# A change to a kernel

A Trainium2 kernel in raw Bass for eight cores. Each change is traced through the code before it is run; then its result is given, and at the end why.

## The inputs

From the reference program:

~~~python
kernel_name = 'mk_adaln_d1_jaxref_1024_7e81a6'
def setup_inputs(seed: int = 0):
    np.random.seed(seed)
    _w = jnp.asarray
    def _L0_attn_setup():
        import jax, jax.numpy as jnp
        import numpy as np
        K_HEADS = 16
        key = jax.random.key(seed)
        k1, k2 = jax.random.split(key)
        z = jax.random.normal(k1, (2, 2048, 1024), dtype=jnp.float32)
        W_qkv = jax.random.normal(k2, (3072, 1024), dtype=jnp.float32) * (1.0 / np.sqrt(1024))
        return {'z': z, 'W_qkv': W_qkv}
    _L0_attn_in = _L0_attn_setup()
    def _L0_ffn_setup():
        import jax, jax.numpy as jnp
        import numpy as np
        HIDDEN = 1024
        INNER = 4096
        def _weight_quant(w):
            scale = 1.0 / jnp.clip(jnp.mean(jnp.abs(w)), 1e-05)
            wq = jnp.clip(jnp.round(w * scale), -1.0, 1.0) / scale
            return w + jax.lax.stop_gradient(wq - w)
        def _act_quant(x):
            scale = 127.0 / jnp.clip(jnp.max(jnp.abs(x), axis=-1, keepdims=True), 1e-05)
            xq = jnp.clip(jnp.round(x * scale), -128.0, 127.0) / scale
            return x + jax.lax.stop_gradient(xq - x)
        def _bitlinear(x, w):
            return jnp.einsum('bsi,oi->bso', _act_quant(x), _weight_quant(w))
        key = jax.random.key(seed)
        k0, k1, k2, k3 = jax.random.split(key, 4)
        x = jax.random.normal(k0, (4, 2048, HIDDEN), dtype=jnp.float32)
        w_gate = jax.random.normal(k1, (INNER, HIDDEN), dtype=jnp.float32) / np.sqrt(HIDDEN)
        w_up = jax.random.normal(k2, (INNER, HIDDEN), dtype=jnp.float32) / np.sqrt(HIDDEN)
        w_down = jax.random.normal(k3, (HIDDEN, INNER), dtype=jnp.float32) / np.sqrt(INNER)
        return {'x': x, 'w_gate': w_gate, 'w_up': w_up, 'w_down': w_down}
    _L0_ffn_in = _L0_ffn_setup()
    _L0_c = _w((lambda *s: np.random.randn(*s).astype(np.float32) * 0.05)(8, 1024))
    _L0_wmod = _w((lambda *s: np.random.randn(*s).astype(np.float32) * 0.05)(1024, 6 * 1024) * (1024 ** -0.5))
    _d = {
        "L0_attn_z": _L0_attn_in["z"],
        "L0_attn_W_qkv": _L0_attn_in["W_qkv"],
        "L0_ffn_w_gate": _L0_ffn_in["w_gate"],
        "L0_ffn_w_up": _L0_ffn_in["w_up"],
        "L0_ffn_w_down": _L0_ffn_in["w_down"],
        "L0_c": _L0_c,
        "L0_wmod": _L0_wmod,
    }
    _x0 = _d["L0_attn_z"]
    _d["L0_attn_z"] = jax.random.normal(jax.random.fold_in(jax.random.key(seed), 1), (8, 2048, 1024), dtype=_x0.dtype)
    del _x0
    return _d
~~~

## The kernel

This version passes the check below. Parts that the changes do not touch are left out, as marked.

~~~python
import numpy as np
import concourse.bass as bass
import concourse.mybir as mybir
from collections import defaultdict, deque, namedtuple
from concourse.bass_utils import run_bass_kernel_spmd
F32 = mybir.dt.float32
BF16 = mybir.dt.bfloat16
I32 = mybir.dt.int32
FP8 = mybir.dt.float8e4
AF = mybir.ActivationFunctionType
ALU = mybir.AluOpType
AX = mybir.AxisListType.X
D, T, NH, DH, NI = 1024, 2048, 16, 64, 4096
NP = NH // 2
NDB = D // 128
RND = 1.5 * 2.0 ** 23
EPS = 1e-5
ROOT = float(127 << 22)
TOP = 320.0
# ... lines 20 to 27 stand in the diff
        self.slots = []
        self.jobs = []
        self.jid = {}
        self.proj = defaultdict(list)
        self.av = defaultdict(list)
        self.rest = defaultdict(list)
# ... lines 34 to 47 left out
    def job(self, kind, a, b, c, n, cost, bank):
        j = len(self.jobs)
        self.jobs.append(Job(kind, a, b, c, n, cost, *self.bank(bank)))
        self.jid[(kind, a, b, c)] = j
        if kind == "qk":
# ... lines 53 to 70 stand in the diff
        scaled, meaned = set(), set()
        def put(kind, a, b, c, first=False):
            n, cost = size[kind]
            (queue.appendleft if first else queue.append)((kind, a, b, c, n, cost))
            st["due"] += n * cost
        def run(slot, budget):
            used = 0.0
            while used < budget:
# ... lines 79 to 86 left out
                J = self.jobs[j]
                i0 = st["at"]
# ... lines 89 to 92 left out
                self.proj[slot].append((j, i0, st["at"]))
                if st["at"] == J.n:
# ... lines 95 to 97 left out
                    if J.kind == "sc":
                        scaled.add(J.a)
# ... lines 100 to 102 left out
        bg.append(("sum", 0, 0))
        bg.extend(("mod", 0, k) for k in range(24, 48))
        bg.append(("sum", 1, 0))
# ... lines 106 to 108 left out
        bg.append(("sum", 2, 0))
# ... lines 110 to 114 left out
        def part(slot, kind, m, k):
            if kind == "scale":
# ... lines 117 to 126 left out
            self.parts[slot].append((kind, m, k))
            return True
        def tick(slot, step, start):
            quiet = not rest and step > rest_end[0] + 1
            for _ in range(len(later)):
# ... lines 132 to 134 left out
                else:
                    later.append((when, what, last))
# ... lines 137 to 139 left out
            if bgs["credit"] and bg and bgs["under"] < 4 and not held[bgs["n"] % 4]:
# ... lines 141 to 149 left out
                if kind != "sum":
                    self.loads[slot].append((kind, m, k))
                ps = {"mean": ["mean"], "tern": ["p1", "p2"], "mod": ["mod"],
                      "sum": ["sum", "scale"] if m != 1 else ["sum", "vb", "scale"]}[kind]
                for i, p in enumerate(ps):
                    later.append((step + bgs["ahead"] + 3 * i, (p, m, k), i == len(ps) - 1))
        def queue_group(c, q):
            todo = [(c, 0, q + 1)] if q < 3 else []
            if c + 1 == NP:
                todo = [(c, 0, n) for n in ((1, 2), (3,), (), ())[q]]
            else:
# ... lines 161 to 166 stand in the diff
                if norm:
                    put("nm", *norm)
                norm = t
            for i, t in enumerate(more):
                put("v", *t, 0)
                if norm and i == 0:
                    put("nm", *norm)
                    norm = None
            if norm:
                put("nm", *norm)
        side, qside, ready, x2 = deque(), deque(), set(), set()
        def ln_stage(slot):
# ... lines 179 to 181 left out
            if name == "scale3":
                ready.add(g)
            if name:
                self.ln[slot].append((g, name))
        def qn_stage(slot):
# ... lines 187 to 189 left out
            if name:
                self.qn[slot].append((g, name))
# ... lines 192 to 219 left out
        while avs:
            s, slot = step, ("s", step)
            self.slots.append(slot)
# ... lines 223 to 302 left out
class View:
# ... lines 304 to 306 left out
    def wait_ge(self, sem, count):
        if self.seen.get(sem.name, 0) < count:
            self.eng.wait_ge(sem, count)
            self.seen[sem.name] = count
def build_nc():
    nc = bass.Bass("TRN2", target_bir_lowering=False)
    plan = Plan()
    def din(name, shape, dt=F32):
        return nc.dram_tensor(name, shape, dt, kind="ExternalInput").ap()
    x_d = din("x", [T, D])
    xT_d = din("xT", [D, T])
# ... lines 318 to 329 left out
    x2_d = nc.dram_tensor("x2d", [4 * NP * 128, 512], F32, kind="Internal").ap()
    td_d = nc.dram_tensor("td", [128, 32768], FP8, kind="Internal").ap()
    out_d = nc.dram_tensor("outT", [D, T], F32, kind="ExternalOutput").ap()
    base = -(-nc.sbuf_base // 32) * 32
    KB = 1024
    def at(name, kb, shape, dt):
        return nc.alloc_sbuf_tensor_at(name, shape, dt, offset=base + int(kb * KB))[:]
# ... lines 337 to 341 left out
    modv = at("modv", 1.53125, [128, 48], F32)
    avec = at("avec", 1.71875, [128, 8], F32)
# ... lines 344 to 349 left out
    rstd = at("rstd", 2.6875, [128, 48], F32)
# ... lines 351 to 353 left out
    m1 = at("m1", 2.5625, [128, 16], F32)
    sc1 = at("sc1", 2.625, [128, 8], F32)
    sc2 = at("sc2", 2.65625, [128, 8], F32)
    o = 3
    tg = at("tg", o, [128, 32768], FP8)
# ... lines 359 to 364 stand in the diff
    mjunk = at("mjunk", o + 60, [128, 1024], F32)
    o = 67
    hA = at("hA", o, [128, NDB * T], BF16)
    o = 99
    Vt = [at("Vt%d" % i, o + 8 * i, [128, 32 * 128], BF16) for i in range(3)]
    Kz = [[at("Kz%d%d" % (i, h), o + 24 + 8 * i + 4 * h, [128, T], BF16) for h in range(2)]
# ... lines 371 to 419 left out
    def bankS(i):
        return psS[:, i * 512:(i + 1) * 512]
    def bankP(i):
        if i > 1:
            return (psA, psD)[i - 2]
        return psP[:, i * 512:(i + 1) * 512]
    def bc3(ap2, rep):
        return ap2.unsqueeze(1).broadcast_to([128, rep, ap2.shape[1]])
# ... lines 428 to 433 stand in the diff
    d_const, d_const2, d_c = sem("d_const"), sem("d_const2"), sem("d_c")
    d_x = [sem("d_x%d" % i) for i in range(16)]
    d_wm = [sem("d_wm%d" % i) for i in range(16)]
    d_wqk = [sem("d_wqk%d" % i) for i in range(2)]
    d_wv = sem("d_wv")
    d_stg = [sem("d_stg%d" % i) for i in range(4)]
    d_td = [sem("d_td%d" % i) for i in range(2)]
    d_xr = [sem("d_xr%d" % i) for i in range(2)]
    d_x2 = [sem("d_x2_%d" % i) for i in range(2)]
    d_x2n = sem("d_x2n")
    d_dt = [sem("d_dt%d" % i) for i in range(4)]
    d_xo = [sem("d_xo%d" % i) for i in range(3)]
    d_out = [sem("d_out%d" % i) for i in range(3)]
    pe_turn, pe_proj, pe_score, pe_av = sem("pe_turn"), sem("pe_proj"), sem("pe_score"), sem("pe_av")
# ... lines 448 to 458 stand in the diff
    sum_done, scale_done = sem("sum_done"), sem("scale_done")
    ln_r, ln_max, lam_done, dg_done, hq_done = sem("ln_r"), sem("ln_max"), sem("lam_done"), sem("dg_done"), sem("hq_done")
    v_ty, v_gup, v_mab, v_comb, v_dg2, v_s2, v_vq, v_ot = (
        sem("v_ty"), sem("v_gup"), sem("v_mab"), sem("v_comb"), sem("v_dg2"), sem("v_s2"),
        sem("v_vq"), sem("v_ot"))
    own_g = sem("own_g")
    fills, x_normp, q_done, p1_done, xo_done = (
        sem("fills"), sem("x_normp"), sem("q_done"), sem("p1_done"), sem("xo_done"))
    cent, aff, siz = sem("cent"), sem("aff"), sem("siz")
    stg_free = [sem("stg_free%d" % i) for i in range(4)]
    jobs, jid = plan.jobs, plan.jid
    def k_ready(c, n):
        J = jobs[jid[("qk", c, 1, n)]]
        return out[J.bank], J.use
    def v_ready(c, u):
        J = jobs[jid[("v", c // 2, u, 0)]]
# ... lines 475 to 477 left out
    def wm_count(k):
        return 16 * sum(wm_slot(i) == wm_slot(k) for i in range(k + 1))
    def wm_before(k):
        return max([i + 1 for i in range(k) if wm_slot(i) == wm_slot(k)], default=0)
    steps = plan.slots
# ... lines 483 to 500 stand in the diff
                                       xin[t][:, db * 128:(db + 1) * 128], ident)
                ins.then_inc(pe_turn, 1)
        def take(b, use):
            if use > 1:
                pe.wait_ge(out[b], use - 1)
        def proj(j, i0, i1):
            J = jobs[j]
            bank = bankP(J.bank)
            if J.kind == "qk":
                c, w, n = J.a, J.b, J.c
                if i0 == 0:
# ... lines 512 to 514 left out
                for i in range(i0, i1):
                    ins = te.matmul(bank, wt[:, (w * 8 + i) * 128:(w * 8 + i + 1) * 128],
                                    hA[:, i * T + n * 512:i * T + (n + 1) * 512],
                                    start=(i == 0), stop=(i == 7))
            elif J.kind == "nm":
# ... lines 520 to 523 left out
            elif J.kind == "v":
                p, u = J.a, J.b
                if i0 == 0:
                    pe.wait_ge(d_wv, 16 * (p + 1))
                    take(J.bank, J.use)
                for i in range(i0, i1):
                    k, db = i // 8, i % 8
                    kt = 2 * u + k
                    ins = te.matmul(bank[:, k * 256:(k + 1) * 256],
                                    hA[:, db * T + kt * 128:db * T + (kt + 1) * 128],
                                    wv[:, db * 256:(db + 1) * 256],
                                    start=(db == 0), stop=(db == 7))
# ... lines 536 to 540 left out
            if i1 == J.n:
                ins.then_inc(pe_proj, 1)
        def scores(s):
# ... lines 544 to 549 left out
            pe.wait_ge(q_done, 4 * c + q + 1)
            for hd in range(2):
                ins = te.matmul(bankS(2 * b + hd), Kz[c % 2][hd][:, kt * 128:(kt + 1) * 128],
# ... lines 553 to 599 left out
        def quant(g, stage):
# ... lines 601 to 607 left out
            elif stage == "spread":
                take(*plan.use[("qspread", g)])
                pe.wait_ge(v_dg2, g + 1)
                for k in range(4):
                    ins = te.matmul(bankP(1)[:, k * 128:(k + 1) * 128], onesf,
                                    dg2[:, k * 128:(k + 1) * 128], start=True, stop=True)
                ins.then_inc(pe_qS, 1)
        def between(slot):
# ... lines 616 to 619 left out
            for piece in plan.proj[slot]:
                proj(*piece)
        def gate_up(g):
# ... lines 623 to 625 left out
            for i in range(16):
# ... lines 627 to 633 left out
                for o_ in range(2):
                    for db in range(8):
                        w = ((2 * i + o_) * 8 + db) * 128
                        ins = te.matmul(bankS(b)[:, o_ * 256:(o_ + 1) * 256], tg[:, w:w + 128],
                                        hq[g % 2][:, db * 256:(db + 1) * 256],
                                        start=(db == 0), stop=(db == 7))
# ... lines 640 to 642 left out
                for o_ in range(2):
                    for db in range(8):
                        w = ((2 * i + o_) * 8 + db) * 128
                        ins = te.matmul(bankS(2 + b)[:, o_ * 256:(o_ + 1) * 256], tu[:, w:w + 128],
                                        hq[g % 2][:, db * 256:(db + 1) * 256],
                                        start=(db == 0), stop=(db == 7))
                ins.then_inc(pe_up, 1)
                between(("A", g, i))
        def down(g):
            gqb = gq[g % 2]
            for dp in range(4):
# ... lines 654 to 659 left out
                for k in range(2):
# ... lines 661 to 670 left out
                        if oc == 31:
                            ins.then_inc(pe_down, 1)
                        if oc == 15 and g < 7:
                            between(("C", g, 4 * dp + 2 * k))
                    if g < 7:
# ... lines 676 to 696 stand in the diff
            s = slot[1]
            if s < LAST:
                for piece in plan.proj[("g", s)]:
                    proj(*piece)
                scores(s)
            for a in plan.av[slot]:
                weigh(a)
            for piece in plan.proj[slot]:
                proj(*piece)
# ... lines 706 to 722 left out
    def scalar_program():
        act, se = View(nc.scalar), nc.scalar
        def spread_out(x):
            var4 = bass.AP(bnm.tensor, 1, [[8, 128], [2, 4]])
            act.wait_ge(x_var, x + 1)
# ... lines 728 to 739 stand in the diff
                sq = plan.sqi[(J.a, J.b, J.c)]
                act.wait_ge(pe_proj, j + 1)
                if sq >= 2:
                    before = [k for k, i in plan.sqi.items() if i == sq - 2][0]
                    act.wait_ge(pe_proj, jid[("nm",) + before] + 1)
                se.activation(sqn[sq % 2], bankP(J.bank), AF.Square).then_inc(act_sq, 1)
        def squared(slot):
            for j, i0, i1 in plan.proj[slot]:
                if i1 == jobs[j].n:
                    squares(j)
        def norm2(g, stage):
            wide = g < 2
            j = int(stage[-1]) if stage[-1].isdigit() else 0
            if stage[:4] == "cast":
# ... lines 754 to 757 left out
                elif g:
                    act.wait_ge(lam_done, g)
                se.activation(lb[b], x2n[:, j * 512:(j + 1) * 512], AF.Copy)
                se.activation(lq[b], x2n[:, j * 512:(j + 1) * 512], AF.Square).then_inc(act_cast, 1)
            elif stage == "root":
                act.wait_ge(out[0], plan.use[("stat0", g)][1])
                se.activation(lvr, lvr, AF.Sqrt, bias=cst[:, 0:1]).then_inc(act_root, 1)
            elif stage[:6] == "affine" and not wide:
                act.wait_ge(cent, 4 * g + j + 1)
                act.wait_ge(vb_done, 1)
                for c in (2 * j, 2 * j + 1):
                    sl = x2n[:, c * 256:(c + 1) * 256]
                    ins = se.activation(sl, sl, AF.Identity, scale=bvec[:, c:c + 1],
                                        bias=modv[:, 24 + c:25 + c])
                ins.then_inc(aff, 1)
            elif stage[:4] == "size" and not wide:
# ... lines 774 to 778 left out
                se.activation(where[j], x2n[:, j * 512:(j + 1) * 512], AF.Abs).then_inc(siz, 1)
        def quant(g, stage):
            if stage[0] == "q":
                i = int(stage[1:])
                act.wait_ge(v_vq, 16 * g + i + 1)
                se.activation(vq[i % 2], vq[i % 2], AF.Identity, bias=cst[:, 1:2]).then_inc(act_off, 1)
                act.wait_ge(act_off, 16 * g + i + 1)
                se.activation(gq[g % 2][:, i * 1024:i * 1024 + 512], vq[i % 2], AF.Identity,
                              bias=cst[:, 2:3]).then_inc(act_gq, 1)
        def between(slot):
# ... lines 789 to 792 left out
            for kind, m, k in plan.parts[slot]:
                if kind == "p2" and (slot[0] != "s" or slot[1] >= LAST):
# ... lines 795 to 798 left out
                    dst = tdo[k % 2] if m == 2 else (tg, tu)[m][:, k * 1024:(k + 1) * 1024]
                    se.activation(dst, stg[b], AF.Identity, bias=cst[:, 2:3],
                                  saturate=False).then_inc(stg_free[b], 1)
        def gate_up(g):
            def size_of(i):
                act.wait_ge(v_gup, 16 * g + i + 1)
                se.activation(sg[i % 3], gup[g % 2][:, i * 512:(i + 1) * 512],
                              AF.Abs).then_inc(act_abs, 1)
            for i in range(16):
                act.wait_ge(v_ty, 16 * g + i + 1)
                se.activation(sg[i % 3], sg[i % 3], AF.Silu).then_inc(act_silu, 1)
                if i:
                    size_of(i - 1)
                between(("A", g, i))
            size_of(15)
        se.dma_start(out=cst, in_=cst_d).then_inc(d_const, 16)
        se.dma_start(out=ident, in_=identf_d).then_inc(d_const, 16)
# ... lines 816 to 837 stand in the diff
                squared(("g", s))
                act.wait_ge(pe_score, s + 1)
                if s >= NPT:
                    act.wait_ge(pe_av, s - NPT + 1)
                se.activation(PT[s % NPT], psS[:, (s % 2) * 1024:(s % 2 + 1) * 1024], AF.Exp,
                              scale=0.125).then_inc(act_exp, 1)
            squared(slot)
# ... lines 845 to 859 left out
    def vector_program():
        dve, ve = View(nc.vector), nc.vector
# ... lines 862 to 867 left out
        def mod_dot(k):
            dve.wait_ge(d_wm[wm_slot(k)], wm_count(k))
            dve.wait_ge(silu_c, 1)
            dve.wait_ge(mod_done, k)
            ve.scalar_tensor_tensor(mjunk, wm[wm_slot(k)], 1.0, cB, ALU.mult, ALU.mult,
                                    accum_out=modv[:, k:k + 1]).then_inc(mod_done, 1)
        def gate_vec(dst, col, done):
            src = modv[:, col:col + 8]
            tq, uq = gtmp[:, 0:8], gtmp[:, 8:16]
            dve.wait_ge(mod_done, col + 8)
            ve.tensor_scalar(tq, src, 0.25, None, ALU.max)
            ve.tensor_scalar(uq, src, -0.25, None, ALU.min)
            then(ve.tensor_scalar(dst, src, 0.0, None, ALU.is_ge))
# ... lines 881 to 883 left out
            then(ve.tensor_mul(dst, dst, tq))
            wait_own()
            ve.tensor_add(dst, dst, uq).then_inc(done, 1)
        def stats(n):
            for i in range(4):
                xs = xin[n * 4 + i]
                dve.wait_ge(d_x[n * 4 + i], 16)
                ve.bn_stats(bns[:, i * 12:i * 12 + 6], xs[:, 0:512])
                then(ve.bn_stats(bns[:, i * 12 + 6:i * 12 + 12], xs[:, 512:1024]))
                wait_own()
                if n and i == 0:
                    dve.wait_ge(x_sd, n)
                ins = ve.bn_aggr(bnm[:, 2 * i:2 * i + 2], bns[:, i * 12:i * 12 + 12])
            ins.then_inc(x_var, 1)
            mu4 = bass.AP(bnm.tensor, 0, [[8, 128], [2, 4]])
            r = rstd[:, 12 * n:12 * n + 12]
            dve.wait_ge(x_var, n + 1)
            dve.wait_ge(x_sd, n + 1)
            then(ve.reciprocal(r[:, 4:8], r[:, 0:4]))
            wait_own()
            ve.scalar_tensor_tensor(r[:, 8:12], mu4, -1.0, r[:, 4:8], ALU.mult,
                                    ALU.mult).then_inc(x_stat, 1)
        def take_out(j):
            J = jobs[j]
            bank = bankP(J.bank)
            if J.kind == "qk":
                c, w, n = J.a, J.b, J.c
                if w:
                    dst = [Kz[c % 2][h][half(h), n * 512:(n + 1) * 512] for h in range(2)]
                    behind = (c - 2) * 64 + 63
                else:
                    dst = [Qz[(4 * c + n) % 3][h][half(h), :] for h in range(2)]
                    behind = (4 * c + n - 3) * 16 + 15
                dve.wait_ge(act_sq, plan.sqi[(c, w, n)] + 1)
                if behind >= 0:
                    dve.wait_ge(pe_score, behind + 1)
                dve.wait_ge(fills, 8)
                ve.tensor_copy(dst[0], bank[half(0), :])
                ve.tensor_copy(dst[1], bank[half(1), :]).then_inc(out[J.bank], 1)
# ... lines 923 to 930 stand in the diff
                        then(ve.reduce_max(nkm[:, 4:5], nkm[:, 0:4], axis=AX))
                        wait_own()
                        then(ve.tensor_scalar(nkm[:, 5:6].bitcast(I32), nkm[:, 4:5].bitcast(I32),
                                              0.5, ROOT, ALU.mult, ALU.add))
                        wait_own()
# ... lines 936 to 941 stand in the diff
                p, u = J.a, J.b
                dve.wait_ge(pe_proj, j + 1)
                dve.wait_ge(fills, 8)
                for i in range(2):
                    c = 2 * p + i
                    if c >= 3:
                        dve.wait_ge(pe_av, (c - 3) * 64 + 64)
                    dst = Vt[c % 3][:, u * 512:(u + 1) * 512].rearrange(
                        "p (k h e) -> p k h e", k=2, h=2)[:, :, :, 0:64]
                    src = bank.rearrange("p (k j h e) -> p k j h e", k=2, j=2, h=2)[:, :, i, :, :]
                    ins = ve.tensor_copy(dst, src)
                ins.then_inc(out[J.bank], 1)
            else:
                ms = mstat[:, 4 * J.a:4 * J.a + 4]
                dve.wait_ge(pe_proj, j + 1)
                ve.tensor_scalar(ms[:, 0:1], bank[:, 0:1], 1.0 / (NI * D), 1e-5, ALU.mult,
# ... lines 958 to 960 left out
        def taken_out(slot):
            for j, i0, i1 in plan.proj[slot]:
                if i1 == jobs[j].n:
                    take_out(j)
# ... lines 965 to 969 left out
        def divide(g):
# ... lines 971 to 974 left out
            ve.tensor_tensor(Rt[lo, :], psA[lo, :], Dt[hi, 0:512], ALU.mult)
            ve.tensor_tensor(Rt[hi, :], psD[lo, :], Dt[hi, 512:1024],
                             ALU.mult).then_inc(div_done, 1)
        def add_residual(g):
# ... lines 979 to 983 left out
            ve.scalar_tensor_tensor(xr[b], Rt, gav[:, c:c + 1], xr[b], ALU.mult,
                                    ALU.add).then_inc(x2_done, 1)
        def norm2(g, stage):
# ... lines 987 to 989 left out
            bank = bankP(0)
            if stage == "var":
                dve.wait_ge(pe_stat, 4 * g + 4)
                then(ve.tensor_scalar(lmu, bank[:, 0:256], 1.0 / D, None, ALU.mult))
# ... lines 994 to 996 left out
                ve.scalar_tensor_tensor(lvr, bank[:, 256:512], 1.0 / D, lrs, ALU.mult,
                                        ALU.subtract).then_inc(out[0], 1)
            elif stage == "recip":
# ... lines 1000 to 1003 left out
            elif stage[:5] == "times" and g:
# ... lines 1005 to 1018 left out
            elif stage[:4] == "size" and wide:
# ... lines 1020 to 1023 left out
                ve.scalar_tensor_tensor(where[j], h, -1.0, h, ALU.mult, ALU.max).then_inc(siz, 1)
# ... lines 1025 to 1073 left out
        def quant(g, stage):
            bank = bankP(1)
# ... lines 1076 to 1079 left out
            elif stage == "maxT":
# ... lines 1081 to 1089 left out
                ve.tensor_scalar(s2, s2, 127.0, None, ALU.mult)
# ... lines 1091 to 1093 left out
                then(ve.tensor_scalar(gm, gm, mstat[:, 4:5], mstat[:, 8:9], ALU.mult, ALU.mult))
                wait_own()
                then(ve.tensor_scalar(gm, gm, 1.0 / (127.0 * 127.0), None, ALU.mult))
                wait_own()
                dve.wait_ge(pe_qS, g)
                for k in range(4):
                    ins = ve.tensor_scalar(dg2[:, k * 128:(k + 1) * 128], ident,
                                           sc2[:, 2 + k:3 + k], None, ALU.mult)
                ins.then_inc(v_dg2, 1)
            elif stage == "spread":
# ... lines 1104 to 1106 left out
            elif stage:
# ... lines 1108 to 1111 left out
                ve.tensor_tensor(
                    vq[i % 2].rearrange("p (o t) -> p o t", o=2),
                    gup[g % 2][:, i * 512:(i + 1) * 512].rearrange("p (o t) -> p o t", o=2),
                    bc3(s2B, 2), ALU.mult).then_inc(v_vq, 1)
        def background(slot):
            for kind, m, k in plan.parts[slot]:
# ... lines 1118 to 1122 left out
                elif kind == "sum":
# ... lines 1124 to 1127 left out
                elif kind == "mod":
                    mod_dot(k)
                elif kind == "vb":
                    dve.wait_ge(mod_done, 40)
                    ve.tensor_scalar(bvec, modv[:, 32:40], 1.0, None, ALU.add).then_inc(vb_done, 1)
                elif kind == "p2" and slot[0] == "s" and slot[1] < LAST:
                    b, use = plan.piece[("tern", m, k)]
# ... lines 1135 to 1141 stand in the diff
        def between(slot):
            for g, stage in plan.ln[slot]:
                norm2(g, stage)
            for g, stage in plan.qn[slot]:
                quant(g, stage)
# ... lines 1147 to 1149 left out
            taken_out(slot)
        def gate_up(g):
# ... lines 1152 to 1155 left out
            def product(i):
# ... lines 1157 to 1160 left out
                ve.tensor_tensor(gb[:, i * 512:(i + 1) * 512], sg[i % 3], bankS(2 + i % 2),
                                 ALU.mult).then_inc(v_gup, 1)
# ... lines 1163 to 1169 left out
            for i in range(16):
# ... lines 1171 to 1173 left out
                ve.tensor_tensor(
                    sg[i % 3].rearrange("p (o t) -> p o t", o=2),
                    bankS(i % 2).rearrange("p (o t) -> p o t", o=2), bc3(alB[g % 2], 2),
                    ALU.mult).then_inc(v_ty, 1)
# ... lines 1178 to 1185 left out
        def down(g):
            for dp in range(4):
# ... lines 1188 to 1194 left out
                if n >= 2:
                    dve.wait_ge(xo_done, n - 1)
                for k in range(2):
                    d = 2 * dp + k
                    ins = ve.scalar_tensor_tensor(
# ... lines 1200 to 1224 stand in the diff
            mod_dot(k)
        gate_vec(gav, 16, gav_done)
        for slot in steps:
            s = slot[1]
            if s < LAST:
                taken_out(("g", s))
# ... lines 1231 to 1233 left out
            taken_out(slot)
# ... lines 1235 to 1256 left out
    def gpsimd_program():
        pool, ge = View(nc.gpsimd), nc.gpsimd
        rows = {"tern": 0, "own": 0, "q": 0}
        def load_wqk(c):
            if c >= 2:
                pool.wait_ge(pe_proj, jid[("qk", c - 2, 0, 3)] + 1)
            ge.dma_start(out=wqk[c % 2], in_=wqk_d[c * 128:(c + 1) * 128, :]).then_inc(d_wqk[c % 2], 16)
        def load_wv(p):
            if p:
                pool.wait_ge(pe_proj, jid[("v", p - 1, 7, 0)] + 1)
            ge.dma_start(out=wv, in_=wv_d[p * 128:(p + 1) * 128, :]).then_inc(d_wv, 16)
        def shift_rows(slot):
            for j, i0, i1 in plan.proj[slot]:
                J = jobs[j]
                if J.kind == "nm" and not J.b and i1 == J.n:
                    c, n = J.a, J.c
                    col = nkm[:, 6 + c % 2:7 + c % 2]
                    qz = Qz[(4 * c + n) % 3]
                    pool.wait_ge(out[J.bank], J.use)
                    pool.wait_ge(km_done, c + 1)
                    pool.wait_ge(p1_done, rows["tern"])
                    pool.wait_ge(q_done, rows["q"])
                    ge.tensor_scalar(qz[0][64:65, :], yrt[64:65, :], col[64:65, :], TOP,
                                     ALU.mult, ALU.add).then_inc(own_g, 1)
                    rows["own"] += 1
                    pool.wait_ge(own_g, rows["own"])
                    ge.tensor_scalar(qz[1][0:1, :], yrt[0:1, :], col[0:1, :], TOP,
                                     ALU.mult, ALU.add).then_inc(q_done, 1)
                    rows["q"] += 1
        def norm2(g, stage):
            j = int(stage[-1]) if stage[-1].isdigit() else 0
            xp = x3[:, 2 * j:2 * j + 2, :]
            if g == 0 and stage[:5] == "times":
                pool.wait_ge(ln_r, 1)
                ge.tensor_tensor(xp, xp, bc3(lrs, 2), ALU.mult).then_inc(own_g, 1)
                rows["own"] += 1
            elif g == 0 and stage[:5] == "minus":
                pool.wait_ge(own_g, rows["own"])
                ge.tensor_tensor(xp, xp, bc3(lmu, 2), ALU.subtract).then_inc(cent, 1)
        def background(slot):
            for kind, m, k in plan.parts[slot]:
                if kind == "p1":
# ... lines 1299 to 1301 left out
                    pool.wait_ge(q_done, rows["q"])
                    ge.tensor_scalar(stg[b], stg[b], mstat[:, 4 * m + 1:4 * m + 2], RND,
                                     ALU.mult, ALU.add).then_inc(own_g, 1)
# ... lines 1305 to 1309 left out
        def between(slot):
# ... lines 1311 to 1313 left out
            shift_rows(slot)
        def add_out(g):
            for dp in range(4):
# ... lines 1317 to 1319 left out
                ge.tensor_tensor(xo[n % 3], xo[n % 3], ot[dp % 2], ALU.add).then_inc(xo_done, 1)
        for i in range(3):
            ge.memset(Vt[i], 1.0)
# ... lines 1323 to 1325 left out
        for i in range(2):
            for h in range(2):
                ge.memset(Kz[i][h], 0.0).then_inc(fills, 1)
                pool.wait_ge(fills, 4 * i + 2 * h + 1)
                row = 64 * (1 - h)
                ge.memset(Kz[i][h][row:row + 1, :], 1.0).then_inc(fills, 1)
                pool.wait_ge(fills, 4 * i + 2 * h + 2)
# ... lines 1333 to 1347 stand in the diff
            if s < LAST and s % 16 == 0:
                c, q = s // 64, s // 16 % 4
                shift_rows(("g", s))
                if q == 3 and c + 2 < NP:
                    load_wqk(c + 2)
                if q == 0 and c % 2 == 0 and c + 2 < NP:
                    load_wv((c + 2) // 2)
            shift_rows(slot)
# ... lines 1356 to 1368 left out
    def sync_program():
        sp, sy = View(nc.sync), nc.sync
        def x_load(t):
            sy.dma_start(out=xin[t], in_=x_d[t * 128:(t + 1) * 128, :]).then_inc(d_x[t], 16)
        def mod_load(k):
            b = wm_slot(k)
            sp.wait_ge(mod_done, wm_before(k))
            sy.dma_start(out=wm[b], in_=wmod_d[k * 128:(k + 1) * 128, :]).then_inc(d_wm[b], 16)
        def load_xr(g):
            b = g % 2
            c, q = g // 4, g % 4
            sp.wait_ge(d_x2[b], 16 * (g // 2))
            sy.dma_start(out=xr[b], in_=xT_d[c * 128:(c + 1) * 128,
                                             q * 512:(q + 1) * 512]).then_inc(d_xr[b], 16)
        def store_x2(g):
            b = g % 2
            c, q = g // 4, g % 4
            sp.wait_ge(x2_done, g + 1)
# ... lines 1387 to 1390 left out
        def norm2(g, stage):
            if stage == "load":
                q, off = g // 2, (g % 2) * 256
                last = 28 + q
                sp.wait_ge(d_x2[last % 2], 16 * (last // 2 + 1))
                if g:
                    sp.wait_ge(hq_done, g)
                sp.wait_ge(pe_proj, jid[("qk", 7, 0, 3)] + 1)
                src = bass.AP(x2_d.tensor, q * NP * 128 * 512 + off,
                              [[512, 128], [128 * 512, NP], [1, 256]])
                sy.dma_start(out=x3, in_=src).then_inc(d_x2n, 16)
        def background(slot):
            for kind, m, k in plan.parts[slot]:
                if kind == "p2" and m == 2:
                    b, use = plan.piece[("tern", m, k)]
                    sp.wait_ge(stg_free[b], use)
                    sy.dma_start(out=td_d[:, k * 1024:(k + 1) * 1024],
                                 in_=tdo[k % 2]).then_inc(d_td[k % 2], 16)
            for kind, m, k in plan.loads[slot]:
                if kind == "mod":
                    mod_load(k)
                else:
                    b, use = plan.piece[(kind, m, k)]
                    sp.wait_ge(pe_turn, 32)
                    if use > 1:
                        sp.wait_ge(stg_free[b], use - 1)
                    src = (wg_d, wu_d, wd_d)[m]
                    sy.dma_start(out=stg[b], in_=src[:, k * 1024:(k + 1) * 1024]).then_inc(d_stg[b], 16)
# ... lines 1419 to 1422 left out
        def down_loads(n):
            g, dp = n // 4, n % 4
            for k in range(2):
                d = 2 * n + k
                b = d % 4
                if d >= 4:
                    sp.wait_ge(pe_down, d - 3)
                if n == 0:
                    for i in range(4):
                        sp.wait_ge(stg_free[i], plan.stg_uses[i])
                if g == 0:
                    for i in range(2):
                        sp.wait_ge(d_td[i], 16 * (2 * d + 2))
# ... lines 1436 to 1438 left out
            sp.wait_ge(d_out[b], 16 * (n // 3))
            src = bass.AP(x2_d.tensor, (g // 2 * NP + 2 * dp) * 128 * 512 + (g % 2) * 256,
                          [[512, 128], [128 * 512, 2], [1, 256]])
            sy.dma_start(out=xo[b].rearrange("p (k t) -> p k t", k=2), in_=src).then_inc(d_xo[b], 16)
        def store(n):
            g, dp = n // 4, n % 4
            sp.wait_ge(xo_done, n + 1)
            dst = bass.AP(out_d.tensor, 2 * dp * 128 * T + g * 256, [[T, 128], [128 * T, 2], [1, 256]])
            sy.dma_start(out=dst, in_=xo[n % 3].rearrange("p (k t) -> p k t",
                                                         k=2)).then_inc(d_out[n % 3], 16)
        def down(g):
            for dp in range(4):
                n = 4 * g + dp
                if n + 1 < 32:
                    down_loads(n + 1)
                if n:
                    store(n - 1)
# ... lines 1456 to 1470 stand in the diff
            mod_load(k)
        load_xr(0)
        load_xr(1)
        for k in range(22, 24):
            mod_load(k)
        for slot in steps:
            for what, g in plan.rest[slot]:
                if what == "add":
                    store_x2(g)
            between(slot)
        for what, g in plan.rest[("end",)]:
            if what == "add":
# ... lines 1483 to 1499 left out
        for b in range(3):
            sp.wait_ge(d_out[b], 16 * len(range(b, 32, 3)))
# ... lines 1502 to 1509 left out
def kernel(L0_attn_z, L0_attn_W_qkv, L0_ffn_w_gate, L0_ffn_w_up, L0_ffn_w_down,
# ... lines 1511 to 1528 left out
    shared = {
        "wmodT": ac(np.asarray(L0_wmod, f32).T), "wqk": wqk, "wv": wv,
# ... lines 1531 to 1548 left out
~~~

## The check

Each version is built for the chip and then run in the instruction-level simulator with its race detector on. The run must end, and the outputs must be finite and agree with the reference within bounds. A version can fail by a data race, a semaphore race, a deadlock, NaN or inf, wrong values, a read of memory that it has not written, or a refusal by the build. The simulator fills memory that was never written with NaN and refuses most reads of bytes that still belong to an earlier tile.

## Change 1, to the kernel above

~~~diff
--- before.py
+++ after.py
@@ -20,8 +20,12 @@
 BANK_GAP = 4
 NPT = 8
 LAST = 32 * 16
-ON_POOL = (1, 2, 3)
-ON_ACT = (range(8), range(8), range(8), (1, 3, 4, 5, 7))
+HEAD = ([("qk", 0, 1, 0), ("v", 0, 0, 0), ("nm", 0, 1, 0), ("qk", 0, 0, 0), ("v", 0, 1, 0),
+         ("nm", 0, 0, 0)],
+        [("qk", 0, 1, 1), ("v", 0, 2, 0), ("nm", 0, 1, 1), ("v", 0, 3, 0)],
+        [("qk", 0, 1, 2), ("v", 0, 4, 0), ("nm", 0, 1, 2), ("v", 0, 5, 0)],
+        [("qk", 0, 1, 3), ("v", 0, 6, 0), ("nm", 0, 1, 3), ("v", 0, 7, 0), ("qk", 1, 1, 0),
+         ("qk", 0, 0, 1), ("nm", 1, 1, 0), ("nm", 0, 0, 1)])
 Job = namedtuple("Job", "kind a b c n cost bank use")
 class Plan:
     def __init__(self):
@@ -53,18 +57,13 @@
             self.sqi[(a, b, c)] = len(self.sqi)
         return j
     def make(self):
-        order = [("qk", 0, 1, 0), ("v", 0, 0, 0), ("v", 0, 1, 0),
-                 ("qk", 0, 1, 1), ("nm", 0, 1, 0), ("v", 0, 2, 0), ("v", 0, 3, 0),
-                 ("qk", 0, 1, 2), ("nm", 0, 1, 1), ("v", 0, 4, 0), ("v", 0, 5, 0),
-                 ("qk", 0, 1, 3), ("nm", 0, 1, 2), ("v", 0, 6, 0), ("nm", 0, 1, 3),
-                 ("qk", 0, 0, 0), ("v", 0, 7, 0), ("nm", 0, 0, 0)]
+        order = [(n, o) for n in range(4) for o in HEAD[n]]
         size = {"qk": (8, 1.0), "nm": (1, 1.0), "v": (16, 0.5), "sc": (1, 0.5)}
         ends = [0.0] * 4
-        for j, o in enumerate(order):
+        for j, (n, o) in enumerate(order):
             self.job(*o, *size[o[0]], j % 4)
             ends[j % 4] = 1e-3 * j
-            self.proj[("P", (0, 0, 0, 1, 1, 1, 1, 2, 2, 2, 2, 3, 3, 3, 3, 3, 3, 3)[j])].append(
-                (j, 0, self.jobs[j].n))
+            self.proj[("P", n)].append((j, 0, self.jobs[j].n))
         ended = len(order)
         queue, st = deque(), {"cur": None, "at": 0, "due": 0.0, "ended": ended, "one": False,
                               "now": 0}
@@ -161,6 +160,7 @@
                 todo += [(c + 1, 1, n) for n in ((0,), (1,), (2, 3), ())[q]]
                 todo += [(c + 1, 0, 0)] if q == 3 else []
             more = [((c + 1) // 2, 2 * q + u) for u in range(2)] if c % 2 and c + 1 < NP else []
+            todo = [t for t in todo if ("qk",) + t not in self.jid]
             norm = None
             for t in todo:
                 put("qk", *t)
@@ -359,6 +359,7 @@
     tu = at("tu", o + 32, [128, 32768], FP8)
     xin = [at("xin%d" % i, (o, o, 145, 173)[i // 4] + 16 * (i // 4 == 1) + 4 * (i % 4),
               [128, 1024], F32) for i in range(16)]
+    xz = [at("xz%d" % n, o + 16 * n, [128, 4096], F32) for n in range(2)]
     wm = [at("wm%d" % i, o + 32 + 4 * i if i < 6 else 67 + 4 * (i - 6) if i < 14 else
              (189, 199)[i - 14], [128, 1024], F32) for i in range(16)]
     cB = at("cB", o + 56, [128, 1024], F32)
@@ -428,6 +429,8 @@
     def half(hd):
         return slice(64 * hd, 64 * hd + 64)
     lo, hi = slice(0, 64), slice(64, 128)
+    def zT(n, db):
+        return bass.AP(xz[n].tensor, db * 128, [[4096, 128], [1024, 4], [1, 128]])
     x3 = x2n.rearrange("p (c t) -> p c t", c=8)
     where = (la[0], la[1], dg1, la[1])
     sem = nc.alloc_semaphore
@@ -448,11 +451,11 @@
     pe_stat, pe_lnT, pe_lnS = sem("pe_stat"), sem("pe_lnT"), sem("pe_lnS")
     pe_gate, pe_up, pe_down = sem("pe_gate"), sem("pe_up"), sem("pe_down")
     pe_qT, pe_qS = sem("pe_qT"), sem("pe_qS")
-    silu_c, x_sd, x_norm0, act_turn = sem("silu_c"), sem("x_sd"), sem("x_norm0"), sem("act_turn")
+    silu_c, x_sd, x_norma, act_turn = sem("silu_c"), sem("x_sd"), sem("x_norma"), sem("act_turn")
     act_sq, act_exp, act_cast, act_root = sem("act_sq"), sem("act_exp"), sem("act_cast"), sem("act_root")
     act_silu, act_abs, act_off, act_gq = sem("act_silu"), sem("act_abs"), sem("act_off"), sem("act_gq")
     own_v = sem("own_v")
-    x_var, x_stat, turn_v, avec_done = sem("x_var"), sem("x_stat"), sem("turn_v"), sem("avec_done")
+    x_var, x_stat, h_done, avec_done = sem("x_var"), sem("x_stat"), sem("h_done"), sem("avec_done")
     mod_done, gav_done, gbv_done, vb_done = sem("mod_done"), sem("gav_done"), sem("gbv_done"), sem("vb_done")
     out = [sem("out%d" % i) for i in range(4)]
     km_done, div_done, x2_done = sem("km_done"), sem("div_done"), sem("x2_done")
@@ -483,18 +486,12 @@
     def tensor_program():
         pe, te = View(nc.tensor), nc.tensor
         def turn(n):
-            if n == 0:
-                pe.wait_ge(x_norm0, 4)
-            else:
-                pe.wait_ge(x_normp, 4 * n)
+            pe.wait_ge(x_norma, (4, 8, 8, 10)[n])
+            pe.wait_ge(x_normp, (0, 0, 4, 6)[n])
             for db in range(8):
                 b = db % 4
                 if 8 * n + db >= 4:
-                    p = 8 * n + db - 4
-                    if p // 8 < 3 or p % 8 in ON_ACT[3]:
-                        pe.wait_ge(act_turn, min(p, 24) + sum(i < p % 8 for i in ON_ACT[3]) * (p >= 24) + 1)
-                    else:
-                        pe.wait_ge(turn_v, sum(i not in ON_ACT[3] for i in range(p % 8)) + 1)
+                    pe.wait_ge(act_turn, 8 * n + db - 3)
                 for i in range(4):
                     t = n * 4 + i
                     ins = te.transpose(bankS(b)[:, i * 128:(i + 1) * 128],
@@ -676,21 +673,20 @@
                         between(("C", g, 4 * dp + 2 * k + 1))
         pe.wait_ge(d_const, 32)
         turn(0)
-        pe.wait_ge(act_turn, 8)
+        turn(1)
+        pe.wait_ge(d_const2, 48)
+        pe.wait_ge(h_done, 8)
         for piece in plan.proj[("P", 0)]:
             proj(*piece)
-        turn(1)
-        turn(2)
-        pe.wait_ge(act_turn, 16)
-        pe.wait_ge(d_const2, 48)
+        pe.wait_ge(h_done, 16)
         for piece in plan.proj[("P", 1)]:
             proj(*piece)
-        turn(3)
+        turn(2)
         pe.wait_ge(act_turn, 24)
         for piece in plan.proj[("P", 2)]:
             proj(*piece)
-        pe.wait_ge(act_turn, 29)
-        pe.wait_ge(turn_v, 3)
+        turn(3)
+        pe.wait_ge(act_turn, 32)
         for piece in plan.proj[("P", 3)]:
             proj(*piece)
         for slot in steps:
@@ -728,12 +724,36 @@
             se.activation(rstd[:, 12 * x:12 * x + 4], var4, AF.Sqrt,
                           bias=cst[:, 0:1]).then_inc(x_sd, 1)
         def turned(n):
-            for db in ON_ACT[n]:
+            for db in range(8):
                 act.wait_ge(pe_turn, 8 * n + db + 1)
-                act.wait_ge(avec_done, 1)
-                se.activation(hA[:, db * T + n * 512:db * T + (n + 1) * 512], bankS(db % 4),
-                              AF.Identity, scale=avec[:, db:db + 1],
-                              bias=modv[:, db:db + 1]).then_inc(act_turn, 1)
+                if n < 2:
+                    se.activation(zT(n, db), bankS(db % 4).rearrange("p (i t) -> p i t", i=4),
+                                  AF.Identity).then_inc(act_turn, 1)
+                else:
+                    act.wait_ge(avec_done, 1)
+                    se.activation(hA[:, db * T + n * 512:db * T + (n + 1) * 512], bankS(db % 4),
+                                  AF.Identity, scale=avec[:, db:db + 1],
+                                  bias=modv[:, db:db + 1]).then_inc(act_turn, 1)
+        def normalized(n, tiles):
+            act.wait_ge(x_stat, n + 1)
+            for i in tiles:
+                xs = xin[n * 4 + i]
+                se.activation(xs, xs, AF.Identity, scale=rstd[:, 12 * n + 4 + i:12 * n + 5 + i],
+                              bias=rstd[:, 12 * n + 8 + i:12 * n + 9 + i]).then_inc(x_norma, 1)
+        def values(slot):
+            for j, i0, i1 in plan.proj[slot]:
+                J = jobs[j]
+                if J.kind == "qk":
+                    squares(j)
+                elif J.kind == "v":
+                    act.wait_ge(pe_proj, j + 1)
+                    act.wait_ge(fills, 8)
+                    for i in range(2):
+                        dst = Vt[i][:, J.b * 512:(J.b + 1) * 512].rearrange(
+                            "p (k h e) -> p k h e", k=2, h=2)[:, :, :, 0:64]
+                        src = bankP(J.bank).rearrange("p (k j h e) -> p k j h e", k=2, j=2, h=2)
+                        ins = se.activation(dst, src[:, :, i, :, :], AF.Copy)
+                    ins.then_inc(out[J.bank], 1)
         def squares(j):
             J = jobs[j]
             if J.kind == "qk":
@@ -816,22 +836,19 @@
         act.wait_ge(d_const, 32)
         act.wait_ge(d_c, 16)
         se.activation(cB, cB, AF.Silu).then_inc(silu_c, 1)
-        spread_out(0)
-        act.wait_ge(x_stat, 1)
-        for i in range(4):
-            se.activation(xin[i], xin[i], AF.Identity, scale=rstd[:, 4 + i:5 + i],
-                          bias=rstd[:, 8 + i:9 + i]).then_inc(x_norm0, 1)
-        turned(0)
-        spread_out(1)
+        for n in range(2):
+            spread_out(n)
+            normalized(n, range(4))
+            turned(n)
         spread_out(2)
-        squared(("P", 0))
-        turned(1)
+        values(("P", 0))
+        values(("P", 1))
         spread_out(3)
         turned(2)
-        squared(("P", 1))
+        normalized(3, (2, 3))
+        values(("P", 2))
         turned(3)
-        squared(("P", 2))
-        squared(("P", 3))
+        values(("P", 3))
         for slot in steps:
             s = slot[1]
             if s < LAST:
@@ -923,8 +940,9 @@
             elif J.kind == "nm":
                 c, w, n = J.a, J.b, J.c
                 dve.wait_ge(pe_proj, j + 1)
-                dve.wait_ge(q_done, sum(jobs[i].kind == "nm" and not jobs[i].b for i in range(j)))
                 if w:
+                    if n == 3 and c >= 2:
+                        dve.wait_ge(q_done, 4 * (c - 1))
                     ve.reduce_max(nkm[:, n:n + 1], bank, axis=AX).then_inc(out[J.bank], 1)
                     if n == 3:
                         dve.wait_ge(out[J.bank], J.use)
@@ -936,6 +954,8 @@
                         ve.tensor_scalar(nkm[:, 6 + c % 2:7 + c % 2], nkm[:, 5:6], -1.0, None,
                                          ALU.mult).then_inc(km_done, 1)
                 else:
+                    if 4 * c + n:
+                        dve.wait_ge(q_done, 4 * c + n)
                     ve.tensor_scalar(yrt.bitcast(I32), bank.bitcast(I32), 0.5, ROOT,
                                      ALU.mult, ALU.add).then_inc(out[J.bank], 1)
             elif J.kind == "v":
@@ -1135,7 +1155,7 @@
                     if m == 2 and k >= 2:
                         dve.wait_ge(d_td[k % 2], 16 * (k // 2))
                     dve.wait_ge(p1_done, plan.p1i[(m, k)] + 1)
-                    dve.wait_ge(pe_turn, 32)
+                    dve.wait_ge(h_done, 16)
                     dst = tdo[k % 2] if m == 2 else (tg, tu)[m][:, k * 1024:(k + 1) * 1024]
                     ve.tensor_scalar(dst, stg[b], -RND, None, ALU.add,
                                      saturate=False).then_inc(stg_free[b], 1)
@@ -1200,25 +1220,31 @@
                         ot[dp % 2][:, k * 256:(k + 1) * 256], bank[:, k * 256:(k + 1) * 256],
                         gbv[:, d:d + 1], gmB[g % 2], ALU.mult, ALU.mult)
                 ins.then_inc(v_ot, 1)
+        def modulate(n):
+            for db in range(8):
+                dve.wait_ge(act_turn, 8 * n + db + 1)
+                dve.wait_ge(avec_done, 1)
+                ve.tensor_scalar(hA[:, db * T + n * 512:db * T + (n + 1) * 512].rearrange(
+                    "p (i t) -> p i t", i=4), zT(n, db), avec[:, db:db + 1], modv[:, db:db + 1],
+                    ALU.mult, ALU.add).then_inc(h_done, 1)
+        def heads_out(slot):
+            for j, i0, i1 in plan.proj[slot]:
+                if jobs[j].kind != "v":
+                    take_out(j)
         stats(0)
+        stats(1)
         for k in range(16):
             mod_dot(k)
         dve.wait_ge(mod_done, 16)
         ve.tensor_scalar(avec, modv[:, 8:16], 1.0, None, ALU.add).then_inc(avec_done, 1)
-        stats(1)
+        modulate(0)
+        modulate(1)
         stats(2)
-        taken_out(("P", 0))
+        heads_out(("P", 0))
+        heads_out(("P", 1))
         stats(3)
-        taken_out(("P", 1))
-        for db in range(8):
-            if db not in ON_ACT[3]:
-                dve.wait_ge(pe_turn, 24 + db + 1)
-                dve.wait_ge(avec_done, 1)
-                ve.tensor_scalar(hA[:, db * T + 1536:db * T + 2048], bankS(db % 4),
-                                 avec[:, db:db + 1], modv[:, db:db + 1], ALU.mult,
-                                 ALU.add).then_inc(turn_v, 1)
-        taken_out(("P", 2))
-        taken_out(("P", 3))
+        heads_out(("P", 2))
+        heads_out(("P", 3))
         dve.wait_ge(d_const, 32)
         dve.wait_ge(d_const2, 48)
         for k in range(16, 24):
@@ -1333,15 +1359,15 @@
         pool.wait_ge(d_wm[9], 16)
         load_wqk(0)
         load_wv(0)
-        for n in range(1, 4):
-            if n == 1:
-                load_wqk(1)
+        load_wqk(1)
+        for n, tiles in ((2, range(4)), (3, range(2))):
             pool.wait_ge(x_stat, n + 1)
-            for i in range(4):
+            for i in tiles:
                 xs = xin[n * 4 + i]
                 ge.tensor_scalar(xs, xs, rstd[:, 12 * n + 4 + i:12 * n + 5 + i],
                                  rstd[:, 12 * n + 8 + i:12 * n + 9 + i], ALU.mult,
                                  ALU.add).then_inc(x_normp, 1)
+        shift_rows(("P", 0))
         shift_rows(("P", 3))
         for slot in steps:
             s = slot[1]
@@ -1456,15 +1482,12 @@
                 for i in range(4 if g < 7 else 0):
                     between(("C", g, 4 * dp + i))
         sy.dma_start(out=cB, in_=bass.AP(c_d.tensor, 0, [[0, 128], [1, D]])).then_inc(d_c, 16)
-        for t in range(4):
+        for t in range(8):
             x_load(t)
         for k in range(16):
             mod_load(k)
-        for t in range(4, 8):
-            x_load(t)
         for dst, src in ((onesb, onesb_d), (bswap, bswap_d), (onesf, onesf_d)):
             sy.dma_start(out=dst, in_=src).then_inc(d_const2, 16)
-        sp.wait_ge(d_wm[12], 16)
         for t in range(8, 16):
             x_load(t)
         for k in range(16, 22):
~~~

### Trace

1. Hunks in order.
- `HEAD` replaces `ON_POOL`/`ON_ACT`.
- `make`: 22 head jobs instead of 18, banks `j % 4`.
- `queue_group`: jobs already in `jid` are dropped.
- `xz[n]`: 16 KiB views at KB 3 and 19. `zT(n, db)` is a strided view of them.
- Semaphores: `x_norma` replaces `x_norm0`, `h_done` replaces `turn_v`.
- PE: new waits in `turn`, new order of `turn` and head groups.
- ACT: `turned` writes `zT` for n<2. `normalized` and `values` are new, and `values` copies V out.
- DVE: narrower `q_done` waits, `p2` waits `h_done`, and `modulate`, `heads_out` and a new order.
- Pool: normalizes six tiles (n=2 all, n=3 two) and calls `shift_rows(("P", 0))`.
- Sync: x tiles 0-7 load first, and the `d_wm[12]` wait goes.

2. `xz` memory. `xin[0..3]` occupy KB 3-19 and `xin[4..7]` KB 19-35, so `xz[0]` and `xz[1]` are exactly those bytes. `zT(n, db)` has offset db*128, tile step 1024, run 128: block db of each of four tiles, the block just transposed. Could ACT overwrite a block PE still reads? ACT waits `pe_turn >= 8n+db+1`, attached to the fourth transpose of that db, and the Trainium skill's TensorE page says matmuls complete in program order. Other db blocks are disjoint. DVE reads `zT` after `act_turn >= 8n+db+1`. The bytes are written by ACT under the same view. All of it is fp32 and per partition, with dim 0 stepping one row of 4096.

3. Normalization counts. `turn` waits `x_norma` 4, 8, 8, 10 and `x_normp` 0, 0, 4, 6. ACT does 4+4, then tiles 2 and 3 of n=3: 10. Pool does 4, then 2: 6. The tiles are disjoint, and each writer waits `x_stat >= n+1`, behind the DVE reads. The counts match.

4. Transpose banks. Transpose p=8n+db reuses the bank of p-4. The wait is `8*n + db - 3` = (p-4)+1. ACT evacuates in order 0..31, so the sole incrementer makes the count exact. For p=4 it is 1; for p=31 it is 28. Scores later reuse psS behind `act_turn >= 32`.

5. hA. `hA` at KB 67-99 covers `wm[6..13]`. Is an hA write ahead of a `mod_dot` read? `modulate` follows `mod_done >= 16` on DVE, and `turned(2)` waits `avec_done`. Loads of k>=16 use `wm_slot`, whose body is left out; its mapping is not altered, and hA's first write still follows `avec_done`. PE reads columns 0-511 after `h_done >= 8`, 512-1023 after 16, and n=2, 3 after `act_turn` 24 and 32. V u=0,1 uses kt 0-3, inside n=0; u=7 uses kt 14, 15, inside n=3. Job (0,0,1) and job (1,1,0) need n=1 and n=0, both ready. No gap.

6. Start-up order. DVE `stats(0)` needs `x_sd` 1, from ACT's first `spread_out`. `stats(1)` needs `x_sd` 2; ACT reaches it after `turned(0)`, which needs only PE and `x_norma` 4. `turned(0)` and `turned(1)` wait no `avec_done`, so there is no cycle with the sixteen `mod_dot`. ACT `spread_out(2)` needs `x_var` 3, from `stats(2)` after `modulate(1)`, which needs `act_turn` 16, already issued. Then `values` P0 and P1 run, and `spread_out(3)` needs `stats(3)`, which follows `heads_out(P1)`; that needs `act_sq` from the ACT work just before. No cycle.

7. Head jobs by bank.
- Bank 0: 0 qk, 4 v1, 8 nm, 12 nm, 16 nm, 20 nm.
- Bank 1: 1 v0, 5 nm, 9 v3, 13 v5, 17 v7, 21 nm.
- Bank 2: 2 nm, 6, 10, 14, 18 qk.
- Bank 3: 3 qk, 7 v2, 11 v4, 15 v6, 19 qk.

ACT increments for v, DVE for the rest. Can two engines satisfy one `out[b]` wait out of turn? Use u starts only after `out[b] >= u-1`, so the release of use u cannot precede that of u-1. For example job 5 waits `out[1] >= 1`, which only ACT's v0 copy can give. The order is fixed.

8. Walking the waits. `sqi`: (0,1,0)=0, (0,0,0)=1, (0,1,1)=2, (0,1,2)=3, (0,1,3)=4, (1,1,0)=5, (0,0,1)=6. First trip: job 2 needs squares of job 0, and ACT does job 0 first. Job 4 needs `out[0] >= 1`, DVE's copy of job 0 after `act_sq` 1. Middle: ACT squares job 10 (sq 3) wait nm of sq 1, job 5, already issued in P0. Last: job 20 needs `out[0] >= 5` from DVE job 16; job 21 needs `out[1] >= 5` from ACT v7 and squares of job 19, whose sq 6 waits job 16. Each lies earlier on its queue. PE waits `d_const2` 48 before P0, so the earlier nm constants are loaded. The exact nm waits are left out.

9. `q_done` and `yrt`. Job 5 writes `yrt` without a wait: nothing earlier holds it. Pool's P0 shift waits `out[1] >= 2` and `km_done >= 1`, the latter from job 16 in P3. Does that stall anything? All pool normalization precedes it. DVE job 21 waits `q_done >= 1` before rewriting `yrt`; pool increments it after its second read, with the first ordered by `own_g`. DVE reaches job 16 first, so no deadlock. Pool's P3 call then shifts job 21 at `out[1] >= 6`.

10. Narrowed key waits. The column `nkm[6 + c % 2]` is rewritten at c from c-2, after all four shifts of c-2: `4*(c-1)`, which is 4 at c=2. At c=1 column 7 is fresh. Job 20 writes `nkm[:, 0:1]` after job 16's reduce read it, same engine and behind `wait_own`. Query jobs run in order (c, n), as `queue_group` adds q+1, then (c+1,0,0), so `4*c + n` equals the earlier shifts. Closed.

11. ACT's V copies. `src[:, :, i, :, :]` and `dst` are both [128, 2, 2, 64], the shapes DVE uses in `take_out`; ACT may read fp32 PSUM and write bf16 SBUF. `fills >= 8` follows the Vt memsets on pool, and p=0 means c=0, 1, so no `pe_av` wait is owed. Qz is used earlier now: line 1333 is the `d_wm[9]` wait, so any Qz memset in the left-out 1323-1325 precedes the Kz fills. K of c=1 has `behind` = -1 and query (0,1) -17, both fresh buffers.

12. Duplicate filter. At c=0, q=0 both (0,0,1) and (1,1,0) are in `jid`, so `todo` is empty and `norm` stays None. Empty groups already exist at c=7, q=2. The tuples match the keys. Scores wait `q_done` and `k_ready`, taken from the job table.

13. tg reuse. DVE `p2` writes tg over `xz`: `h_done >= 16` means all `zT` reads are finished, and those follow the transposes of tiles 0-7. Tiles 8-15 lie elsewhere; stg loads keep `pe_turn >= 32`. ACT's own `p2` wait is left out, but its slots come at `LAST` or later.

14. Sync. Tiles 8-15 at KB 145-161 and 173-189 overlap no `wm` slot (35-59, 67-99, 189, 199). The removed wait only delayed those loads. Their first later writers still follow `turn(3)`.

15. Left out: how `weigh` first takes psA and psD, whose head use counts rise from 4 to 5 each. A constant there would be stale, but no printed line shows one.

16. Weighing: no printed line breaks an order or closes a cycle. The riskiest new access is ACT's in-place write of `zT` over tiles PE transposes, closed by `act.wait_ge(pe_turn, 8 * n + db + 1)`. The forecast is a pass, with the residual doubt in step 15.

Verdict before the run: it passes the check (chance of passing: 80 in 100).

### Result

The version passed the check. It also gave the right result on a Trainium2 chip.

## Why change 1 passed

A near version deadlocked:

~~~text
DeadlockException: Deadlock detected!
simulate(): machine quiescent with 5 timeline(s) still parked — deadlock:
  Core 0: ACT waits for PE, PE waits for ACT.
  Core 0: ACT is stuck at I-11330 (EventSemaphore, just before kernel.py:755): pe_proj (Sem160) is 4 and must be >= 5. PE I-314 (Matmult, kernel.py:529) would add 1, but comes 16 instructions after I-298, where PE is stuck; 158 more instructions would add to it.
  Core 0: PE is stuck at I-298 (EventSemaphore, just before kernel.py:529): out0 (Sem192) is 0 and must be >= 1. ACT I-11332 (Activation, kernel.py:755) would add 1, but comes 2 instructions after I-11330, where ACT is stuck; 100 more instructions would add to it.
[cut]
~~~

From that version to this one:

~~~diff
--- before.py
+++ after.py
@@ -841,9 +841,9 @@
             normalized(n, range(4))
             turned(n)
+        spread_out(2)
         values(("P", 0))
-        spread_out(2)
         values(("P", 1))
+        spread_out(3)
         turned(2)
-        spread_out(3)
         normalized(3, (2, 3))
         values(("P", 2))
@@ -941,6 +941,7 @@
                 c, w, n = J.a, J.b, J.c
                 dve.wait_ge(pe_proj, j + 1)
-                dve.wait_ge(q_done, sum(jobs[i].kind == "nm" and not jobs[i].b for i in range(j)))
                 if w:
+                    if n == 3 and c >= 2:
+                        dve.wait_ge(q_done, 4 * (c - 1))
                     ve.reduce_max(nkm[:, n:n + 1], bank, axis=AX).then_inc(out[J.bank], 1)
                     if n == 3:
@@ -954,4 +955,6 @@
                                          ALU.mult).then_inc(km_done, 1)
                 else:
+                    if 4 * c + n:
+                        dve.wait_ge(q_done, 4 * c + n)
                     ve.tensor_scalar(yrt.bitcast(I32), bank.bitcast(I32), 0.5, ROOT,
                                      ALU.mult, ALU.add).then_inc(out[J.bank], 1)
~~~

The easiest place to break was ACT's program order against DVE's. DVE runs `stats(2)` before `heads_out(("P", 0))`, and `stats` waits `x_sd, n + 1`, here 3, which only ACT's `spread_out(2)` supplies. The line that keeps it right is `spread_out(2)` ahead of `values(("P", 0))`.

The near version had these two swapped. ACT handled jobs 0, 1 and 3, then parked on job 4: `pe_proj` 4, needing 5. PE was parked on job 4's `take`, `out0` 0, needing 1. The message names ACT's own V copy as a supplier. By the code, bank 0's first release is DVE's copy of job 0, and DVE cannot get past `stats(2)` to make it: the `x_sd` 3 it needs stands behind ACT's parked `values(("P", 0))`. The cycle is ACT, PE, DVE, ACT.

The wider `q_done` wait closes a second cycle (not run). Key norm job 8 would wait `q_done` 1, for query norm job 5. Pool's shift for job 5 waits `km_done` 1, which DVE gives only at job 16, behind job 8. Here a key norm waits only `if n == 3 and c >= 2`.

The deciding rule is from the code: each engine's program is in order, so a wait must not sit ahead of an instruction that its own supplier depends on.

The trace in hindsight. The forecast was right. Step 6 decided it: it places `spread_out(2)` before "`values` P0 and P1" and traces `x_sd`, `x_var` and `act_turn` without a cycle. It did not say that the reverse order would deadlock. Step 9 closes the `yrt` and `km_done` path, and step 10 the narrowed key wait. The bank lists, `sqi` values, use counts and the rise from 4 to 5 in step 15 recount correctly.

Steps 5, 8, 11, 13 and 15 touched left-out lines: `wm_slot`, the norm waits, a Qz memset, an ACT wait and `weigh`. The passing run settles step 15's doubt in the simulator; the chip's right result is separate evidence.

To carry over. When evacuations move between engines and bank order interleaves them, follow each bank's first release through every engine's program order, including statistics handshakes placed before it. When a job moves earlier, recount waits computed from the job order.
